# A change to a kernel

A Trainium2 kernel in Tile. Each change is traced through the code before it is run; then its result is given, and at the end why.

## The inputs

From the reference program:

~~~python
kernel_name = 'mk_conv_seq_d2_conv_nchw512_f4ee38'
~~~

The reference program's inputs, by name, type and shape:

~~~text
x: float32 [8, 512, 32, 32]
L0_conv_gn_weight: float32 [512]
L0_conv_gn_bias: float32 [512]
L0_conv_w_qkv: float32 [1536, 512]
L0_conv_b_qkv: float32 [1536]
L0_conv_w_proj: float32 [512, 512]
L0_conv_b_proj: float32 [512]
L1_conv_gamma: float32 [512]
L1_conv_beta: float32 [512]
L1_conv_q_w: float32 [512, 512]
L1_conv_q_b: float32 [512]
L1_conv_k_w: float32 [512, 512]
L1_conv_k_b: float32 [512]
L1_conv_v_w: float32 [512, 512]
L1_conv_v_b: float32 [512]
L1_conv_p_w: float32 [512, 512]
L1_conv_p_b: float32 [512]
~~~

## The kernel

This version passes the check below. Parts that the changes do not touch are left out, as marked.

~~~python
from contextlib import ExitStack
import concourse.bass as bass
import concourse.tile as tile
from concourse import mybir
from concourse.bass import ds, ts
from concourse.masks import make_identity
from concourse._compat import with_exitstack
F32 = mybir.dt.float32
I32 = mybir.dt.int32
AF = mybir.ActivationFunctionType
ALU = mybir.AluOpType
AX = mybir.AxisListType
# ... lines 13 to 19 stand in the diff
def two_attention_blocks_kernel(
    ctx: ExitStack,
    tc: tile.TileContext,
    x: bass.AP,
# ... lines 24 to 27 left out
):
    nc = tc.nc
    B, C, T = x.shape
    KC = C // P
    HT = T // 2
    NS = T // P
    const = ctx.enter_context(tc.tile_pool(name="const", bufs=1))
    small = ctx.enter_context(tc.tile_pool(name="small", bufs=3))
# ... lines 36 to 43 left out
    def matmul(*args, **kw):
        tc.keep_in_program_order(nc.tensor.matmul(*args, **kw))
    def transpose(*args):
        tc.keep_in_program_order(nc.tensor.transpose(*args))
# ... lines 48 to 54 left out
    dram = ctx.enter_context(tc.tile_pool(name="dram", bufs=1, space=bass.MemoryType.DRAM))
    products = {n: dram.tile([C, C], F32, name=f"product_{n}") for n in "mz"}
    weights = {"q": w[0], "k": w[1], "v": w[2], "p": w[3], **products}
    class GroupNorm:
        def __init__(self, layer, uid, pinned=False, halves=False):
# ... lines 60 to 62 left out
        def half_stats(self, c, half, xh):
            if self.st[c] is None:
                self.st[c] = small.tile([P, 2, 6], F32, tag="bnst", bufs=8, name=f"bnst_{self.uid}_{c}")
            stats = nc.vector.bn_stats(self.st[c][:, half, :], xh)
# ... lines 67 to 70 left out
        def stats(self, c, xt):
# ... lines 72 to 88 left out
        def affine(self, ps):
            self.over_group(ps, self.dv)
            ve = small.tile([P, KC], F32, tag="ve", name=f"ve_{self.uid}")
            nc.vector.tensor_scalar(ve, ps, EPS, None, ALU.add)
            rstd = small.tile([P, KC], F32, tag="rstd", name=f"rstd_{self.uid}")
            nc.gpsimd.tensor_tensor(rstd, ve, mhalf, ALU.pow)
            self.s = small.tile([P, KC], F32, tag="s", bufs=4, name=f"s_{self.uid}")
# ... lines 96 to 98 left out
            self.b = small.tile([P, KC], F32, tag="b", bufs=4, name=f"b_{self.uid}")
            nc.gpsimd.tensor_tensor(self.b, pcols(f"gn_b{self.layer}"), ms, ALU.subtract)
        def apply(self, engine, dst, src, c):
            s, b = self.s[:, c : c + 1], self.b[:, c : c + 1]
            if engine is nc.scalar:
                tc.keep_in_program_order(nc.scalar.activation(dst, src, AF.Identity, bias=b, scale=s))
            else:
                engine.tensor_scalar(dst, src, s, b, ALU.mult, ALU.add)
    def left_sums(lo, hi, s124, add, sub):
        n = len(lo)
        s1, s2, s4 = ([f(j) for j in range(n)] for f in s124)
        a11, a21, a12, a22 = [l[0] for l in lo], [l[1] for l in lo], [h[0] for h in hi], [h[1] for h in hi]
        steps = [lambda j=j: add(s1[j], a21[j], a22[j]) for j in range(n)]
        steps += [lambda j=j: sub(s2[j], s1[j], a11[j]) for j in range(n)]
        steps += [lambda j=j: sub(a21[j], a11[j], a21[j]) for j in range(n)]
        steps += [lambda j=j: sub(s4[j], a12[j], s2[j]) for j in range(n)]
        return {1: a11, 2: a12, 3: s4, 4: a22, 5: s1, 6: s2, 7: a21}, steps
    def right_sums(lo, hi, t124, sub):
        n = len(lo)
        t1, t2, t4 = ([f(j) for j in range(n)] for f in t124)
        b11, b12, b21, b22 = [l[0] for l in lo], [l[1] for l in lo], [h[0] for h in hi], [h[1] for h in hi]
        steps = [lambda j=j: sub(t1[j], b12[j], b11[j]) for j in range(n)]
        steps += [lambda j=j: sub(t2[j], b22[j], t1[j]) for j in range(n)]
        steps += [lambda j=j: sub(b12[j], b22[j], b12[j]) for j in range(n)]
        steps += [lambda j=j: sub(t4[j], b21[j], t2[j]) for j in range(n)]
# ... lines 124 to 129 stand in the diff
        rowpool = ctx.enter_context(tc.tile_pool(name="rows", bufs=3, space=bass.MemoryType.DRAM))
        stretches = B * (2 * KC + 1)
        all_rows = dram.tile([stretches, 2, 4, P], F32, name="all_rows")
        taken = []
        apool = ctx.enter_context(tc.tile_pool(name="kept", bufs=2, space=bass.MemoryType.DRAM))
        spool = ctx.enter_context(tc.tile_pool(name="spill", bufs=2, space=bass.MemoryType.DRAM))
        ps_acc = ctx.enter_context(tc.tile_pool(name="ps_acc", bufs=2, space=bass.MemoryType.PSUM))
        def big_tile(name, shape=(P, T)):
            return big.tile(list(shape), F32, tag="big", name=name)
        def pair_tile(name):
            return big_tile(name, (P, 2, HT))
        def acc_tile(name):
            return ps_acc.tile([P, HT], F32, tag="acc", name=name)
        ps_pools = []
        ps_stack = ctx.enter_context(ExitStack())
        def psum_pools(stage, bufs):
            finish()
            ps_stack.close()
            ps_pools[:] = [
                ps_stack.enter_context(
                    tc.tile_pool(name=f"ps_{stage}_{n}", bufs=bufs, space=bass.MemoryType.PSUM)
                ) for n in "abc"
            ]
        def load_x(b, c, what):
            t = big_tile(f"{what}_{b}_{c}")
            nc.sync.dma_start(t, x[b, c * P : (c + 1) * P, :])
            return t
        background = []
        def run_background(n):
            for _ in range(min(n, len(background))):
                background.pop(0)()
        tail = []
        def finish():
            while tail:
                tail.pop(0)()
        def wino(uid, mm, done, middle=(6, 2, 5, 7), hooks=(), after=(), back=2):
            hooks = list(hooks)
            ps, t1, u2, u3 = {}, {}, {}, {}
            bank = {1: "a", 2: "a", 6: "b", 7: "b", 4: "b", 5: "c", 3: "c"}
            def u_tile(what, i):
                return upool.tile([P, HT], F32, tag=f"{what}{i}", bufs=2 if what == "t" else 1, name=f"{what}{i}_{uid}")
# ... lines 171 to 173 left out
            def step(p):
                n = bank[p]
                for i in range(2):
                    start = (n, i) not in ps
                    if start:
                        ps[n, i] = ps_pools["abc".index(n)].tile([P, HT], F32, tag="ps", name=f"ps{n}{i}_{uid}")
                    mm(p, i, ps[n, i], start)
                    if p == 1:
                        t1[i] = u_tile("t", i)
                        nc.scalar.copy(t1[i], ps["a", i])
                    elif p == 2:
                        done(i, 0, 0, ps["a", i], None)
                    elif p == 6:
                        upper(u2, i, "u")
                    elif p == 7:
                        upper(u3, i, "w")
                        done(i, 1, 1, ps["c", i], u3[i])
                    elif p == 4:
                        done(i, 1, 0, ps["b", i], t1[i])
                    elif p == 3:
                        done(i, 0, 1, ps["c", i], u2[i])
                run_background(back)
                for f in hooks.pop(0) if hooks else ():
# ... lines 197 to 201 left out
            tail.extend([lambda: step(4), lambda: step(3), *after])
        wdram = {n: dram.tile([P, 7, 2, C // 2], F32, name=f"sums_{n}") for n in weights}
        def weight_factors(t):
            return {p: t[:, ORDER.index(p), :, :] for p in range(1, 8)}
        def prepare(n):
# ... lines 207 to 209 left out
            for p, kh, mh in ((1, 0, 0), (7, 0, 1), (4, 1, 1), (2, 1, 0)):
                load = nc.sync.dma_start(f[p], half(kh, mh))
                if n == "v":
                    tc.keep_in_program_order(load)
            _, steps = left_sums(
                [(f[1], f[7])], [(f[2], f[4])], (lambda j: f[5], lambda j: f[6], lambda j: f[3]),
                lambda *a: tc.keep_in_program_order(nc.vector.tensor_add(*a)),
                lambda *a: tc.keep_in_program_order(nc.vector.tensor_sub(*a)),
# ... lines 218 to 224 stand in the diff
                u = wpool.tile([P, 4, 7, P], F32, tag="w", name=f"prepare2_{n}")
                u = [u[:, i, :, :] for i in range(4)]
            else:
                u = [big_tile(f"prepare2_{n}_{i}", (P, 7, P)) for i in range(4)]
# ... lines 229 to 231 left out
            for dst, x, y, op in (
                (s1, a21, a22, ALU.add), (s2, s1, a11, ALU.subtract), (s3, a11, a21, ALU.subtract),
                (s4, a12, s2, ALU.subtract),
            ):
                tc.keep_in_program_order(engine.tensor_tensor(dst, x, y, op))
            for j, f in enumerate((a11, a12, s4, a22, s1, s2, s3)):
# ... lines 238 to 246 left out
        def load_weight(pin=lambda ins: ins):
            if uses:
                n = uses.pop(0)
                t = wpool.tile([P, 7 * C], F32, tag="w", name=f"w_{n[0]}_{len(uses)}")
                if isinstance(n, tuple):
# ... lines 252 to 254 left out
                    pin(nc.sync.dma_start(t, wdram2[n[0]][:, 4 * i : 4 + 3 * i]))
                else:
                    t = t.rearrange("p (i k m) -> p i k m", i=7, k=2)
                    pin(nc.sync.dma_start(t, wdram[n]))
                loaded.append((n, t))
        def weight_part(n):
            name, t = loaded.pop(0)
            assert name == n
            return t
        def weight(n):
            return weight_factors(weight_part(n))
        def image_factors(h, uid, sub=nc.vector.tensor_sub):
            tiles = [pair_tile(f"t{i}_{uid}") for i in (1, 2, 4)]
            halves = lambda t: (t[:, :HT], t[:, HT:])
            return right_sums(
                [halves(t) for t in h[:2]], [halves(t) for t in h[2:]],
                [lambda j, t=t: t[:, j, :] for t in tiles], sub,
            )
        def by_channel(wf, hf, uid, done, **kw):
            def mm(p, i, ps, start):
                for k in range(2):
                    matmul(ps, wf[p][:, k, ts(i, P)], hf[p][k], start=start and k == 0, stop=k == 1, skip_group_check=True)
            wino(uid, mm, done, **kw)
        def by_token(wf, hf, name, **kw):
            out = [big_tile(f"{name}_{j}", (P, 2, C)) for j in range(NS // 2)]
            def mm(p, i, ps, start):
                for jj in range(2):
                    for k in range(2):
                        matmul(
                            ps[:, ts(jj, C // 2)], hf[p][k][:, ts(2 * i + jj, P)], wf[p][:, k, :],
                            start=start and (jj, k) == (0, 0), stop=(jj, k) == (1, 1), skip_group_check=True,
                        )
            def done(i, r, c, ps, u):
                dst = out[2 * c + i][:, :, ts(r, C // 2)]
                src = ps.rearrange("p (a b) -> p a b", a=2)
                if u is None:
                    nc.scalar.copy(dst, src)
                else:
                    nc.vector.tensor_add(dst, src, u.rearrange("p (a b) -> p a b", a=2))
            wino(name, mm, done, **kw)
            return out
        def biased(out, bias):
            def done(i, r, c, ps, u):
                oc = 2 * r + i
                dst = out[oc][:, ts(c, HT)]
                if u is None:
                    nc.scalar.activation(dst, ps, AF.Identity, bias=bias[:, oc : oc + 1])
                else:
                    nc.vector.scalar_tensor_tensor(dst, ps, bias[:, oc : oc + 1], u, ALU.add, ALU.add)
            return done
        def channel_tiles(name):
            return [big_tile(f"{name}_{c}") for c in range(KC)]
        def conv(wf, hf, bias, name, **kw):
            out = channel_tiles(name)
            by_channel(wf, hf, name, biased(out, bias), **kw)
            return out
        def inner_factors(hf, uid, pin=lambda ins: ins, engine=nc.gpsimd):
            f, steps = {}, []
            for p in ORDER:
                t = big_tile(f"inner{p}_{uid}", (P, 4, 2 * P))
                t1, t2, t3, t4 = (t[:, i, :] for i in range(4))
                b11, b12, b21, b22 = (hf[p][k][:, ts(i, 2 * P)] for k in range(2) for i in range(2))
                f[p] = {1: b11, 2: b21, 3: b22, 4: t4, 5: t1, 6: t2, 7: t3}
                def make(engine=engine, ops=((t1, b12, b11), (t2, b22, t1), (t3, b22, b12), (t4, b21, t2))):
                    for dst, x, y in ops:
                        pin(engine.tensor_tensor(dst, x, y, ALU.subtract))
                steps.append(make)
            return f, steps
        def query_factors(f, uid):
            t = big_tile(f"inner_{uid}", (P, 4, 2 * P))
            s1, s2, s3, s4 = (t[:, i, :] for i in range(4))
            a11, a21, a12, a22 = (f[k][:, ts(i, 2 * P)] for k in range(2) for i in range(2))
            for dst, x, y, op in (
                (s1, a21, a22, ALU.add), (s2, s1, a11, ALU.subtract), (s3, a11, a21, ALU.subtract),
                (s4, a12, s2, ALU.subtract),
            ):
                tc.keep_in_program_order(nc.gpsimd.tensor_tensor(dst, x, y, op))
            return {1: a11, 2: a12, 3: s4, 4: a22, 5: s1, 6: s2, 7: s3}
        def inner_steps(uid, parity, k, mm, add, y, x, extra, after7, final, early=()):
# ... lines 334 to 339 left out
            def put(dst, n, at):
                if x is None:
                    (d,) = dst
                    nc.scalar.copy(d, ps[n])
                else:
                    add(dst, ps[n], x(*at))
            def step(j):
                if j == 1:
# ... lines 348 to 350 left out
                    nc.scalar.copy(ps["b"], ps["a"])
                elif j == 6:
                    mm(ps["b"], 6, False)
                    put([keep_tmp("u2", "u")], "b", (0, 1))
                    extra(0, 1, True, False)
                elif j == 2:
# ... lines 357 to 387 left out
        def conv2(n, f, bias, name, hooks=(), after=(), by_tokens=False):
# ... lines 389 to 397 left out
            def add(dst, ps, x):
# ... lines 399 to 408 left out
            def more(dst, x, y, r, cc):
                (d,), (x,), (y,) = (blocks([at], r, cc) for at in (dst, x, y))
                nc.gpsimd.tensor_tensor(d, x, y, ALU.add)
            def biased_half(i, c):
                if bias is not None:
                    for r in range(2):
                        oc = 2 * i + r
                        t = out[oc][:, ts(c, HT)]
                        tc.keep_in_program_order(nc.scalar.activation(t, t, AF.Identity, bias=bias[:, oc : oc + 1]))
            def pair(s, products, y, x, final):
                def written(r, cc):
                    to = blocks(y, r, cc)
                    if s < 3 or bias is None:
# ... lines 422 to 424 left out
                def mm(ps, j, start):
                    for i, p in enumerate(products):
                        wt = w[:, i, j - 1, :]
                        if not by_tokens:
                            matmul(ps[:, i, :], wt, f[p][j], start=start and i == 0, stop=True, skip_group_check=True)
                            continue
                        for h in range(2):
                            matmul(
                                ps[:, i, ts(h, P)], f[p][j][:, ts(h, P)], wt,
                                start=start and (i, h) == (0, 0), stop=True, skip_group_check=True,
                            )
                def extra(r, cc, read, done):
                    if products == (7,):
                        if read:
                            more((0, 1), (0, 1), (1, 1), r, cc)
                        if done:
                            more((1, 1), (1, 0), (1, 1), r, cc)
                inner_steps(
                    f"{name}_{s}", s % 2, len(products), mm, add, written, x and (lambda *at: blocks(x, *at)),
                    extra, hooks.pop(0) if hooks else (), final,
                )
            weights2 = [weight_part((n, 0))]
            pair(0, (1, 5), [(1, 0), (1, 1)], None, [])
            pair(1, (2, 6), [(0, 0), (0, 1)], [(1, 0), (1, 0)], [load_weight, lambda: biased_half(0, 0)])
            weights2.append(weight_part((n, 1)))
# ... lines 450 to 456 stand in the diff
                for i in range(4):
                    matmul(
                        sums[ts(i, 32), t, :, :], ones, totals[t][:, :, ts(i, P)],
                        start=t == 0, stop=t == n - 1, skip_group_check=True,
                    )
            rows = all_rows[len(taken) : len(taken) + n]
            taken.extend(totals)
            line = rpool.tile([P, 2, 2, P], F32, tag="line", bufs=1, name=f"line_{uid}")[:, :n]
            queue = direct or nc.sync
            lines = lambda d: d.rearrange("t j i n -> i (t j) n"), line[0:P:32].rearrange("p t a b -> p (t a) b")
            if direct:
# ... lines 468 to 474 stand in the diff
                flat = lambda t: t.rearrange("t j i n -> (t j i n)").rearrange("(p m) -> p m", p=P)
                queue.dma_start(cols, flat(raw_rows))
                recs = small.tile([P, 16], F32, tag="recs", name=f"recs_{uid}")[:, : n * 8]
                nc.vector.reciprocal(recs, cols)
                queue.dma_start(flat(rows), recs)
            if across:
                r = pair_tile(f"r_{uid}")
                for j in range(2):
                    row = rows[0, j : j + 1].rearrange("j i n -> j (i n)")
                    queue.dma_start(r[:, j, :], row.to_broadcast([P, HT]))
            else:
                r = rpool.tile([P, 2, HT], F32, tag="r", bufs=1, name=f"r_{uid}")[:, :n]
                for j in range(2):
                    row = rows[:, j : j + 1].rearrange("t o i n -> o t (i n)")
                    queue.dma_start(r[ts(j, 64)], row.to_broadcast([64, n, HT]))
            return r
# ... lines 491 to 502 stand in the diff
                            matmul(
# ... lines 504 to 518 stand in the diff
                            matmul(
                                av[ts(j, 64), :], v(s, 2 * hp + j),
# ... lines 521 to 530 stand in the diff
                    nc.scalar.copy(dst, av)
                    totals.append(total)
                    if hp < KC - 1 or store:
                        if tb == 0:
                            continue
                        dst = a[hp].rearrange("p (t n) -> p t n", t=2)
# ... lines 537 to 561 stand in the diff
            def blocks(at, r, cc):
                return [e[at[1], cc, at[0]][:, :, ts(r, 2 * P)]]
            def add(dst, ps, x):
                nc.vector.tensor_add(dst[0], ps, x[0])
            def more(dst, x, y, r, cc):
# ... lines 567 to 582 stand in the diff
                    for i in range(2):
                        matmul(
                            ps[:, i, :], f[p][j][:, ts(i, P)], g2[p][j], start=start and i == 0, stop=True, skip_group_check=True
                        )
                def extra(r, cc, read, written):
                    if p == 6 and written:
                        more((0, 1), (1, 0), (1, 1), r, cc)
                    if p == 7 and written:
                        more((1, 1), (1, 0), (1, 1), r, cc)
                inner_steps(
                    f"{uid}_{s}", s % 2, 2, mm, add, lambda *at: blocks(y, *at), x and (lambda *at: blocks(x, *at)),
# ... lines 594 to 614 stand in the diff
            def mm(p, i, ps, start):
                for k in range(4):
                    matmul(
                        ps, zf[p][k // 2][:, k % 2, ts(i, P)], ef[p][k], start=start and k == 0, stop=k == 3, skip_group_check=True
                    )
            def done(i, row, c, ps, u):
                oc = 2 * row + i
                o = acc_tile(f"o_{uid}_{oc}_{c}") if (row, c) == (1, 1) else ps
                if u is not None:
                    nc.vector.tensor_add(o, ps, u)
                nc.vector.tensor_mul(o, o, r[:, c, :])
                xh = xt[oc][:, ts(c, HT)]
# ... lines 627 to 634 stand in the diff
        def ps_tile(n, name):
            return acc_tile(name) if n == "acc" else ps_pools["abc".index(n)].tile([P, HT], F32, tag="ps", name=name)
        def spread(f, n):
# ... lines 638 to 645 stand in the diff
                for o in range(KC):
                    transpose(pt[o][:, ts(kc, P)], wt[kc][:, ts(o, P)], ident[0])
            spread(lambda o, copy: tc.keep_in_program_order(copy(t[o], pt[o])), KC)
            return t
        def product(lhs, rhs, nm, hooks=(), bank="a"):
            hooks = dict(hooks)
            ts_ = [pair_tile(f"prod{nm}_{h}") for h in range(2)]
            for ic in range(KC):
                ps = ps_tile(bank, f"ps_w{nm}_{ic}")
                for kc in range(KC):
                    matmul(ps, lhs[kc][:, ts(ic, P)], rhs[kc], start=(kc == 0), stop=(kc == KC - 1))
                    if ic * KC + kc in hooks:
                        hooks[ic * KC + kc]()
                nc.scalar.copy(ts_[ic // 2][:, ic % 2, :], ps)
                if ic % 2:
                    nc.sync.dma_start(
                        products[nm][ts(ic // 2, C // 2), :].rearrange("(kc p) o -> p kc o", p=P), ts_[ic // 2]
                    )
        def bias_products(lhs):
            n = len(lhs)
            ps = acc_tile("ps_bias")
            for kc in range(KC):
                for i, (m, vec) in enumerate(lhs):
                    matmul(ps[32 * i : 32 * i + 1, :], pcol(vec, kc), m[kc], start=(kc == 0), stop=(kc == KC - 1))
            row = big_tile("bias_rows")
            rows = dram.tile([n, C], F32, name="bias_rows_dram")
            for i in range(n):
                nc.vector.tensor_copy(row[32 * i : 32 * i + 1, :C], ps[32 * i : 32 * i + 1, :])
            nc.sync.dma_start(rows, row[0 : 32 * n : 32, :C])
            cols = const.tile([P, n, KC], F32, name="bias_cols")
            for i in range(n):
# ... lines 677 to 690 stand in the diff
            hf, steps = image_factors(h0, "h0_0")
            def normed():
                norm.affine(acc_tile("gvar_0_0")[:, :KC])
                for c in range(KC):
                    norm.apply(nc.scalar if c % 2 else nc.gpsimd, h0[c], h0[c], c)
# ... lines 696 to 703 stand in the diff
            for n in "qk":
                background.extend(first[n][1])
            v = by_token(weight_factors(first["v"][0]), hf, "v0_0", middle=(2, 5, 6, 7), back=4)
            finish()
            run_background(len(background))
# ... lines 709 to 711 left out
            background.extend(lambda c=c: norm1.stats(c, x1[c]) for c in range(len(x1)))
            q = conv(weight_factors(first["q"][0]), hf, pcols("bq0"), "q0_0")
            keep2("q", first["q"][0])
            keep2("k", first["k"][0])
            t, steps = prepare("m")
            k = conv(weight_factors(first["k"][0]), hf, pcols("bk0"), "k0_0", hooks=[[], [], [], [], steps])
            finish()
# ... lines 719 to 725 stand in the diff
            keep2("p", p0)
            keep("p", p0)
            bias = bias_products([(wk, "bq1"), (raw_p, "bv1"), (raw_p0, "bv0")])
            product(wv, raw_p, "z", bank="b")
            norm1.affine(acc_tile("gvar_0_1")[:, :KC])
# ... lines 731 to 738 stand in the diff
                ],
            }
            return lambda s, head: v[s // 2][:, s % 2, ts(head, 64)], q, k, norm1, later
# ... lines 742 to 744 left out
        def load_again(b, c, what):
            t = big_tile(f"{what}_{b}_{c}")
            nc.sync.dma_start(t, spills[b][c])
            return t
        def all_background():
            run_background(len(background))
        def begun(load, norm, b, what):
            t = [None] * KC
            def start(c):
                t[c] = load(b, c, what)
# ... lines 755 to 758 left out
        def factors_ahead(h, loads, applies, uid):
            made, hooks = {}, [[] for _ in range(5)]
            def begin():
                for f in loads:
                    f()
                hf, t = image_factors(h, uid)
                made["inner"], inner = inner_factors(hf, uid)
                hooks[1] += applies[:1]
                hooks[2] += [applies[1], inner[0], *t[:2]]
                hooks[3] += [*applies[2:], inner[1], *t[2:4]]
                hooks[4] += [*inner[2:4], lambda: background.extend([*t[4:6], *inner[4:6], *t[6:], inner[6]])]
            hooks[0].append(begin)
            return hooks, made
        def projection(b, af, xt, hooks=()):
            norm = GroupNorm(1, f"1_{b}", pinned=b > 0)
            stats, rest = [], []
            def residual(i, r, c, ps, u):
                oc = 2 * r + i
                xh = xt[oc][:, ts(c, HT)]
                tc.keep_in_program_order(
# ... lines 779 to 790 left out
            def store():
# ... lines 792 to 794 left out
            by_channel(
                weight("p"), af, f"p_{b}", residual, middle=(5, 6, 7, 2), hooks=[[], [], hooks, [], [add_rest]],
                after=[load_weight, store],
            )
            return norm, stats
        def projection2(b, inner, hooks):
# ... lines 801 to 805 left out
            def store():
# ... lines 807 to 809 left out
            stats = [lambda c=c: norm.stats(c, xt[c]) for c in range(KC)]
# ... lines 811 to 844 left out
        def layer1_scores(b, inner, hooks=()):
# ... lines 846 to 848 left out
            gf, gsteps = left_sums(
                [halves(t) for t in g[:2]], [halves(t) for t in g[2:]], [lambda j, t=t: t[:, j, :] for t in stiles],
                lambda *a: tc.keep_in_program_order(nc.vector.tensor_add(*a)),
                lambda *a: tc.keep_in_program_order(nc.vector.tensor_sub(*a)),
            )
            return gf, gsteps
        def layer1_rest(b, inner, gf, gsteps, stats, hooks, ahead):
            first = query_factors(gf[1], f"1_1_{b}")
            total, ef = scores1(inner, gf, gsteps, first, f"1_{b}", stats)
            state = {}
            def sums():
                state["r"] = reciprocals([total], f"1_{b}", True, nc.sync)
            z = by_token(
                weight("z"), hf, f"z1_{b}", hooks=[*hooks, [sums]], back=3,
                after=[load_weight, lambda: background.extend(zsteps)],
# ... lines 864 to 866 left out
            stiles = [big_tile(f"sz{i}_{b}", (P, 2, 2, C // 2)) for i in (1, 2, 4)]
# ... lines 868 to 873 left out
        here = lambda *t: tc.keep_in_program_order(nc.vector.tensor_sub(*t))
        x1, plan = None, {}
        for b in range(B):
            extra = [[] for _ in range(2 * 2 * KC)]
            for i, fs in later.items():
                extra[i] += fs
            later = {}
            last = b + 1 == B
            if b > 0:
                h, uid = x1, f"h1_{b - 1}"
            else:
                h, loads, applies = begun(load_x, norm0, 1, "h0")
                uid = "h0_1"
                for f in loads:
                    f()
                plan = {2 * c + 3: [f] for c, f in enumerate(applies)}
# ... lines 890 to 905 stand in the diff
            psum_pools(f"attention_{b}", 1)
            if last:
                scaled, _ = attention0(b, q, k, v, a, extra)
                for f in steps[4:7]:
# ... lines 910 to 912 left out
                for f in ih:
                    f()
                norm1, stats = projection(b, af, xt, [*scaled, steps[7]])
                gf, gsteps = layer1_scores(b - 1, inner)
                _, _, mean, affine = norm_hooks(norm1, f"1_{b}")
                h, loads, applies = begun(load_again, norm1, b, "h1")
                ahead = [loads, *([f] for f in applies)]
                layer1_rest(b - 1, inner, gf, gsteps, stats, [[], mean, [], affine], ahead)
# ... lines 921 to 928 stand in the diff
                gf, gsteps = layer1_scores(b - 1, inner)
                h, loads, applies = begun(load_x, norm0, b + 1, "h0")
                ahead, made = factors_ahead(h, loads, applies, f"h0_{b + 1}")
                ahead[0][:0], ahead[3][:0] = scaled[:1], scaled[1:]
                layer1_rest(b - 1, inner, gf, gsteps, [], [[]] * 4, ahead)
                v, norm0 = values(b + 1, made["inner"])
                inner = made["inner"]
            else:
                v, norm0 = values(1, inner, [[], [], [], [lambda: [f() for f in scaled]]])
            again = [None] * KC
            def load_a(c):
                again[c] = big_tile(f"again_{b}_{c}")
                nc.sync.dma_start(again[c], kept[c])
            inner_a = {}
            def factors_of_a():
                af, t = image_factors(again, f"a_{b}")
                f, ia = inner_factors(af, f"a_{b}", tc.keep_in_program_order)
                inner_a.update(f)
                for f in (*t[:2], ia[0]):
                    f()
                q_hooks[0] += [ia[1], *t[2:4], ia[2]]
                q_hooks[1] += [ia[3], *t[4:6]]
                q_hooks[3] += [ia[4]]
                p_hooks[0] += [*t[6:], ia[5], ia[6]]
            q_hooks, p_hooks = ([[] for _ in range(4)] for _ in range(2))
            q, k = keys_and_queries(
                b + 1, inner, norm0, [lambda c=c: load_a(c) for c in range(KC)], [factors_of_a], q_hooks
            )
            x1, plan = projection2(b, inner_a, p_hooks)
        hf, steps = image_factors(h, f"h1_{B - 1}")
        inner, sums2 = inner_factors(hf, f"h1_{B - 1}")
        for f in steps + sums2:
            f()
        gf, gsteps = layer1_scores(B - 1, inner)
        layer1_rest(B - 1, inner, gf, gsteps, [], [[]] * 4, ())
        finish()
        assert len(taken) == stretches
        every = big_tile("every_row", (P, stretches * 8))
        nc.sync.dma_start(every, all_rows.rearrange("s j i n -> (s j i n)").rearrange("(p m) -> p m", p=P))
        good = small.tile([P, 2], F32, tag="good", name="good")
        for i, (op, limit, within) in enumerate(
            ((ALU.min, RECIPROCALS_MIN, ALU.is_ge), (ALU.add, RECIPROCALS_MAX, ALU.is_le))
        ):
            extreme = small.tile([P, 1], F32, tag="extreme", name=f"extreme{i}")
            nc.vector.tensor_reduce(extreme, every, AX.X, op)
# ... lines 974 to 978 left out
        nc.vector.tensor_scalar(flag, ps[0:1, 0:1], -1.0, float(P), ALU.mult, ALU.add)
    def general_path(b, ctx):
        imgs = ctx.enter_context(tc.tile_pool(name="gimg", bufs=1))
        qkpool = ctx.enter_context(tc.tile_pool(name="gqka", bufs=1))
        work = ctx.enter_context(tc.tile_pool(name="gwork", bufs=2))
        ps_sc = ctx.enter_context(tc.tile_pool(name="gps_sc", bufs=2, space=bass.MemoryType.PSUM))
        ps_acc = ctx.enter_context(tc.tile_pool(name="gps_acc", bufs=2, space=bass.MemoryType.PSUM))
        wpool = ctx.enter_context(tc.tile_pool(name="gw", bufs=2))
        ident = qkpool.tile([P, P], F32, tag="ident", name="g_ident")
        make_identity(nc, ident)
# ... lines 989 to 993 left out
            return ps_acc.tile([P, HT], F32, tag="acc", name=name)
# ... lines 995 to 1052 left out
        for hp in range(KC):
# ... lines 1054 to 1103 left out
def kernel(**inputs):
# ... lines 1105 to 1108 left out
    B, C, H, W = x.shape
    NH, KC = 8, C // P
# ... lines 1111 to 1131 left out
    args = [nc.dram_tensor(n, a.shape, mybir.dt.from_np(a.dtype), kind="ExternalInput").ap() for n, a in arrays.items()]
    args.append(nc.dram_tensor("out", (B, C, H * W), F32, kind="ExternalOutput").ap())
# ... lines 1134 to 1137 left out
~~~

## The check

Each version is built for the chip and then run in the instruction-level simulator with its race detector on. The run must end, and the outputs must be finite and agree with the reference within bounds. A version can fail by a data race, a semaphore race, a deadlock, NaN or inf, wrong values, a read of memory that it has not written, or a refusal by the build. The simulator fills memory that was never written with NaN and refuses most reads of bytes that still belong to an earlier tile. Tile gives a tile its slot at its first write; tiles of one tag take their slots in the order in which the code first writes them, while other ready work may be reordered; a deadlock over slots is found when the kernel is built. The race detector takes semaphore waits and drains, with what follows from them, as order. Queue order serves between TensorE's matmuls and transposes, except in the row-tile case below; on another engine it does not order a compute instruction's write after an earlier compute instruction's read, whatever the distance. It also counts as data races, when nothing orders them, two engines on one PSUM bank and 32-partition quadrant, reads included; two matmuls from different row tiles of one tiling mode into one bank and quadrant; and two Pool instructions in which different Q7 cores both read or both write the same 16 partitions, the cores being counted from each operand's start partition. A wait on an engine's compute instruction covers its earlier compute instructions. Most reads of SBUF or PSUM bytes last written under another tensor's name are refused, padding included.

## Change 1, to the kernel above

~~~diff
--- before.py
+++ after.py
@@ -13,7 +13,7 @@
 P = 128
 EPS = 1e-5
 ORDER = (1, 5, 2, 6, 7, 3, 4)
-NBIG = 34
+NBIG = 25
 RECIPROCALS_MIN, RECIPROCALS_MAX = 1e-20, 1e20
 PARAMS = ["gn_w0", "gn_b0", "bq0", "bk0", "bv0", "bp0", "gn_w1", "gn_b1", "bq1", "bk1", "bv1", "bp1"]
 @with_exitstack
@@ -124,6 +124,8 @@
         return {1: b11, 2: b21, 3: b22, 4: t4, 5: t1, 6: t2, 7: b12}, steps
     def main_path(ctx):
         big = ctx.enter_context(tc.tile_pool(name="big", bufs=NBIG))
+        epool = ctx.enter_context(tc.tile_pool(name="epool", bufs=1))
+        exps = epool.tile([P, 9, 2, HT], F32, tag="exps", name="exps")
         wpool = ctx.enter_context(tc.tile_pool(name="wpool", bufs=3))
         upool = ctx.enter_context(tc.tile_pool(name="upool", bufs=1))
         rpool = ctx.enter_context(tc.tile_pool(name="rpool", bufs=2))
@@ -218,7 +220,7 @@
             )
             return t, steps
         def keep(n, t):
-            nc.sync.dma_start(wdram[n], t)
+            return nc.sync.dma_start(wdram[n], t)
         wdram2 = {n: dram.tile([P, 7, 7, P], F32, name=f"sums2_{n}") for n in "qkmvp"}
         def keep2(n, t, engine=nc.gpsimd):
             if engine is nc.gpsimd:
@@ -450,7 +452,7 @@
             pair(2, (7,), [(1, 0)], [(0, 1)], [lambda: biased_half(1, 1)])
             pair(3, (3, 4), [(0, 1), (1, 0)], [(0, 1), (1, 0)], [load_weight, *after])
             return out
-        def reciprocals(totals, uid, across, direct=None):
+        def reciprocals(totals, uid, across, direct=None, copy=nc.vector.tensor_copy):
             n = len(totals)
             sums = acc_tile(f"sums_{uid}")[:, : n * 2 * P].rearrange("p (t a b) -> p t a b", t=n, a=2)
             for t in range(n):
@@ -468,7 +470,7 @@
                 nc.vector.reciprocal(line, sums)
                 queue.dma_start(lines[0](rows), lines[1])
             else:
-                nc.vector.tensor_copy(line, sums)
+                copy(line, sums)
                 raw_rows = rowpool.tile([n, 2, 4, P], F32, tag=f"rows{n}", name=f"rows_{uid}")
                 queue.dma_start(lines[0](raw_rows), lines[1])
                 cols = small.tile([P, 16], F32, tag="cols", name=f"cols_{uid}")[:, : n * 8]
@@ -491,12 +493,16 @@
         def attention0(b, q, k, v, a, extra, store=None):
             n = 0
             scaled, totals, behind = [], [], []
+            sums, due = [], {}
+            after_sc, whole = exps[:, 4], lambda lo, hi: exps[:, lo:hi].rearrange("p s j n -> p (j n) s")
             for hp in range(KC):
                 for tb in (0, 1) if hp < KC - 1 or store else (1, 0):
                     uid = f"0_{b}_{hp}_{tb}"
                     total = pair_tile(f"sum_{uid}")
-                    es = []
-                    for s in range(NS):
+                    flat = total.rearrange("p j n -> p (j n)")
+                    stretch = n // NS
+                    es = [exps[:, s + s // 4] for s in range(NS)]
+                    for s, e in enumerate(es):
                         sc = ps_pools[(0, 2, 1)[n % 3]].tile([P, 2, HT], F32, tag="sc", name=f"sc_{uid}_{s}")
                         n += 1
                         for j in range(2):
@@ -504,15 +510,19 @@
                                 sc[:, j, :], k[hp][ts(j, 64), ts(s, P)], q[hp][ts(j, 64), ts(tb, HT)],
                                 start=True, stop=True,
                             )
-                        e = pair_tile(f"e_{uid}_{s}")
                         nc.scalar.activation(e, sc, AF.Exp, scale=(C // 8) ** -0.5)
-                        if s == 1:
+                        if store:
+                            if s == 3:
+                                nc.vector.tensor_reduce(after_sc.rearrange("p j n -> p (j n)"), whole(0, 4), AX.X, ALU.add)
+                            elif s == NS - 1:
+                                nc.vector.tensor_reduce(flat, whole(4, 9), AX.X, ALU.add)
+                        elif s == 1:
                             nc.vector.tensor_add(total, es[0], e)
                         elif s > 1:
                             nc.vector.tensor_add(total, total, e)
-                        es.append(e)
-                    for f in extra.pop(0) if extra else ():
+                    for f in [*sums, *(extra.pop(0) if extra else ())]:
                         f()
+                    sums = []
                     av = acc_tile(f"av_{uid}")
                     for s in range(NS):
                         for j in range(2):
@@ -521,10 +531,10 @@
                                 es[s][:, j, :], start=(s == 0), stop=(s == NS - 1),
                             )
                     after = extra.pop(0) if extra else []
-                    if not (store and hp == KC - 1):
+                    if store:
+                        after = [*after, *due.pop(stretch, ())]
+                    else:
                         after, scaled = [*scaled, *after], []
-                    elif tb == 1:
-                        after, scaled = [*after, *scaled], []
                     for f in after:
                         f()
                     dst = a[hp][:, ts(tb, HT)]
@@ -537,25 +547,28 @@
                     else:
                         dst = dst.rearrange("p (t n) -> p t n", t=1)
                     direct = store is None and (hp, tb) == (KC - 1, 0)
-                    engine = nc.gpsimd if hp == KC - 1 and not direct else nc.vector
+                    engine = nc.gpsimd if store or hp == KC - 1 and not direct else nc.vector
                     scaled = []
                     def scale(hp=hp, dst=dst, totals=totals, uid=uid, direct=direct, engine=engine, scaled=scaled):
-                        r = reciprocals(totals, uid, False, nc.scalar if direct else None)
+                        copy = nc.scalar.copy if store and hp < KC - 1 else nc.vector.tensor_copy
+                        r = reciprocals(totals, uid, False, nc.scalar if direct else None, copy)
                         scaled.append(lambda: tc.keep_in_program_order(engine.tensor_tensor(dst, dst, r, ALU.mult)))
                         if store:
                             scaled.append(lambda: store(hp))
                     totals = []
-                    if store and hp == KC - 1:
+                    if not store:
+                        scale()
+                    elif hp < KC - 1:
+                        sums.append(scale)
+                        due[stretch + 2] = scaled
+                    else:
                         behind.append(scale)
-                    else:
-                        scale()
-            assert not extra
+            assert not extra and not sums and not due
             return scaled, behind
         def scores1(f, gf, gsteps, first, uid, stats):
             scale = C**-0.5
-            e = {(c, cc, r): pair_tile(f"e_{uid}_{c}{cc}{r}") for r in range(2) for c in range(2) for cc in range(2)}
+            e = {(c, cc, r): exps[:, 5 * r + 2 * c + cc] for r in range(2) for c in range(2) for cc in range(2)}
             total = pair_tile(f"sum_{uid}")
-            parts = [pair_tile(f"sum{r}_{uid}") for r in range(2)]
             g2 = {1: first}
             def factors(p):
                 g2[p] = query_factors(gf[p], f"{p}_{uid}")
@@ -567,16 +580,15 @@
                 tc.keep_in_program_order(
                     nc.gpsimd.tensor_tensor(blocks(dst, r, cc)[0], blocks(x, r, cc)[0], blocks(y, r, cc)[0], ALU.add)
                 )
-            def exps(r, c):
+            def exponentials(r, c):
                 for cc in (1, 0):
                     nc.scalar.activation(e[c, cc, r], e[c, cc, r], AF.Exp, scale=scale)
-            def add_up(r, c):
-                on = lambda dst, x, y: lambda: tc.keep_in_program_order(nc.gpsimd.tensor_tensor(dst, x, y, ALU.add))
-                if r == c:
-                    return [on(parts[r], e[c, 0, r], e[c, 1, r])]
+            def add_up(r):
+                every = exps[:, 5 * r : 5 * r + 4].rearrange("p s i n -> p n (s i)")
                 return [
-                    *(on(parts[r], parts[r], e[c, cc, r]) for cc in range(2)),
-                    on(total[:, r, :], parts[r][:, 0, :], parts[r][:, 1, :]),
+                    lambda n=n: tc.keep_in_program_order(
+                        nc.vector.tensor_reduce(total[:, r, ts(n, P)], every[:, ts(n, P), :], AX.X, ALU.add)
+                    ) for n in range(HT // P)
                 ]
             def product(s, p, y, x, before, small, after7=(), final=()):
                 def mm(ps, j, start):
@@ -594,21 +606,20 @@
                     extra, after7, final, [lambda: background.extend(small), *(lambda q=q: factors(q) for q in before)],
                 )
             product(0, 1, (1, 0), None, [2], stats[:3] + gsteps[:2])
-            product(1, 2, (0, 0), (1, 0), [5], gsteps[2:4], (), [lambda: exps(0, 0)])
+            product(1, 2, (0, 0), (1, 0), [5], gsteps[2:4], (), [lambda: exponentials(0, 0)])
             product(2, 5, (1, 1), None, [6, 4], gsteps[4:] + stats[3:5])
             product(3, 6, (1, 0), (1, 0), [7, 3], [])
             product(4, 7, (1, 0), (1, 0), [], stats[5:7])
-            product(5, 3, (0, 1), (0, 1), [], stats[7:10] + add_up(0, 0), [lambda: exps(1, 1)], [lambda: exps(0, 1)])
+            product(5, 3, (0, 1), (0, 1), [], stats[7:10], [lambda: exponentials(1, 1)], [lambda: exponentials(0, 1)])
             product(
-                6, 4, (1, 0), (1, 0), [], stats[10:] + add_up(1, 1) + add_up(0, 1), (),
-                [lambda: exps(1, 0), lambda: background.extend(add_up(1, 0) + steps)],
+                6, 4, (1, 0), (1, 0), [], stats[10:] + add_up(0), (),
+                [lambda: exponentials(1, 0), lambda: background.extend(add_up(1) + steps)],
             )
             t = [[pair_tile(f"t{n}_{uid}_{cc}") for cc in range(2)] for n in (1, 2, 4)]
-            engines = [nc.vector] * 4 + [nc.gpsimd] * 4
             fs, steps = right_sums(
                 [(e[0, cc, 0], e[0, cc, 1]) for cc in range(2)], [(e[1, cc, 0], e[1, cc, 1]) for cc in range(2)],
                 [lambda cc, n=n: t[n][cc] for n in range(3)],
-                lambda *a: engines.pop(0).tensor_tensor(*a, ALU.subtract),
+                lambda *a: tc.keep_in_program_order(nc.gpsimd.tensor_tensor(*a, ALU.subtract)),
             )
             return total, {p: [x[:, i, :] for x in fs[p] for i in range(2)] for p in fs}
         def values1(b, zf, ef, r, xt, uid, hooks):
@@ -627,8 +638,8 @@
                 nc.vector.scalar_tensor_tensor(xh, o, obias[1][:, oc : oc + 1], xh, ALU.add, ALU.add)
                 nc.sync.dma_start(out[b, oc * P : (oc + 1) * P, ts(c, HT)], xh)
             wino(f"av_{uid}", mm, done, middle=(2, 5, 6, 7), hooks=hooks, back=4)
-        def raw(n, i):
-            ts_ = [pair_tile(f"raw{n}_{h}") for h in range(2)]
+        def raw(n, i, slot=None):
+            ts_ = [pair_tile(f"raw{n}_{h}") if slot is None else exps[:, slot + h] for h in range(2)]
             for kc in range(KC):
                 nc.sync.dma_start(ts_[kc // 2][:, kc % 2, :], w[i, ts(kc, P), :])
             return [ts_[kc // 2][:, kc % 2, :] for kc in range(KC)]
@@ -638,8 +649,8 @@
             for i in range(n):
                 f(i, nc.scalar.copy if i % 2 else nc.vector.tensor_copy)
         ident = []
-        def natural(wt, nm, banks):
-            ts_ = [pair_tile(f"nat{nm}_{h}") for h in range(2)]
+        def natural(wt, nm, banks, slot):
+            ts_ = [exps[:, slot + h] for h in range(2)]
             t = [ts_[o // 2][:, o % 2, :] for o in range(KC)]
             pt = [ps_tile(banks[o // 2], f"tr_w{nm}_{o}") for o in range(KC)]
             for kc in range(KC):
@@ -677,14 +688,14 @@
                 nc.sync.dma_start(cols[:, i, :], rows[i].rearrange("(c p) -> p c", p=P))
             return [cols[:, i, :] for i in range(n)]
         def prologue():
-            ident.append(big_tile("ident", (P, P)))
+            ident.append(exps[:, 4, 0, :P])
             make_identity(nc, ident[0])
-            raw_k = raw("k", 5)
-            raw_q = raw("q", 4)
+            raw_k = raw("k", 5, 0)
+            raw_q = raw("q", 4, 2)
             h0 = [load_x(0, c, "h0") for c in range(KC)]
             first = {n: prepare(n) for n in "vqk"}
-            wk = natural(raw_k, "k", ("a", "b"))
-            wq = natural(raw_q, "q", ("c", "acc"))
+            wk = natural(raw_k, "k", ("a", "b"), 5)
+            wq = natural(raw_q, "q", ("c", "acc"), 7)
             norm = GroupNorm(0, "0_0", pinned=True)
             for c in range(KC):
                 norm.stats(c, h0[c])
@@ -696,8 +707,8 @@
             product(
                 wq, wk, "m", {6: lambda: norm.group_mean(acc_tile("gmean_0_0")[:, :KC]), 9: normed},
             )
-            raw_v = raw("v", 6)
-            raw_p = raw("p", 7)
+            raw_v = raw("v", 6, 0)
+            raw_p = raw("p", 7, 2)
             for f in first["v"][1]:
                 f()
             background.extend(steps)
@@ -719,7 +730,7 @@
             p0, p0_steps = prepare("p")
             raw_p0 = raw("p0", 3)
             keep2("m", t)
-            wv = natural(raw_v, "v", "bc")
+            wv = natural(raw_v, "v", "bc", 7)
             norm1.group_mean(acc_tile("gmean_0_1")[:, :KC])
             for f in p0_steps:
                 f()
@@ -731,8 +742,8 @@
             t, steps = prepare("z")
             load = lambda: load_weight(tc.keep_in_program_order)
             later = {
-                1: steps, 2: [lambda: keep("z", t), load, load], 5: [load],
-                12: [
+                3: steps, 4: [lambda: tc.keep_in_program_order(keep("z", t)), load], 8: [load], 12: [
+                    load,
                     lambda: tc.keep_in_program_order(nc.vector.tensor_copy(ubias, bias[0])),
                     lambda: tc.keep_in_program_order(nc.vector.tensor_add(obias[1], bias[1], pcols("bp1"))),
                     lambda: tc.keep_in_program_order(nc.vector.tensor_add(obias[0], bias[2], pcols("bp0"))),
@@ -890,16 +901,15 @@
             for i, fs in plan.items():
                 extra[i] += fs
             a = channel_tiles(f"a0_{b}")
-            hf, t = image_factors(h, uid, here)
+            on_pool = lambda *t: tc.keep_in_program_order(nc.gpsimd.tensor_tensor(*t, ALU.subtract))
+            hf, t = image_factors(h, uid, here if last else on_pool)
             inner, ih = inner_factors(hf, uid, tc.keep_in_program_order)
-            V = nc.vector
             af, steps = image_factors(a, f"a_{b}", here)
             if last:
                 plan = {9: t[:2], 11: t[2:4], 13: [*t[4:6], *steps[:2]], 15: [*t[6:], *steps[2:4]]}
             else:
                 plan = {
-                    9: [*t[:2], lambda: ih[0](V)], 11: [*t[2:4], lambda: ih[1](V), lambda: ih[3](V)],
-                    13: [lambda: ih[2](V)], 15: t[4:],
+                    9: [*t[:2], ih[0]], 11: [*t[2:4], ih[1], ih[3]], 13: [ih[2], *t[4:6], ih[4]], 15: [*t[6:], ih[5]],
                 }
             for i, fs in plan.items():
                 extra[i] += fs
@@ -921,8 +931,7 @@
                 break
             kept = apool.tile([KC, P, T], F32, tag="kept", name=f"kept_{b}")
             scaled, behind = attention0(b, q, k, v, a, extra, lambda hp: nc.sync.dma_start(kept[hp], a[hp]))
-            for f in ih[4:]:
-                f()
+            ih[6]()
             psum_pools(f"products_{b}", 2)
             tail.extend(behind)
             if b > 0:
~~~

### Trace

1. The hunks, in order.
- `NBIG` falls from 34 to 25 slots of tag "big".
- New pool `epool` holds one tile `exps` [P, 9, 2, HT].
- `keep` returns its DMA.
- `reciprocals` takes a `copy` engine for `line` from PSUM `sums`.
- `attention0`: `es` becomes slots of `exps`; with `store`, two `tensor_reduce` replace the adds; `scale` and `scaled` are deferred through `sums` and `due`; the multiply moves to GpSimd.
- `scores1`: `e` moves into `exps`, `parts` goes, `add_up` becomes VectorE reduces, the `right_sums` steps all run on GpSimd.
- `raw`, `natural`, `ident` move into `exps`.
- `later` hooks move: 1 to 3, 2 to 4, loads at 4, 8, 12.
- `t` and `ih` steps move to GpSimd for images that are not last.

2. Sizes. The name gives C = 512, so KC = 4. `es` uses `s + s // 4` in nine slots and `whole(4, 9)`, which fits NS = 8, T = 1024, HT = 512. A big slot is 1024 × 4 = 4096 bytes per partition. Nine slots freed are 36864 bytes; `exps` is 9 × 2 × 512 × 4 = 36864 bytes. SBUF use is unchanged, and no PSUM tile is added.

3. Prologue slots. `raw_k` takes 0 and 1, `raw_q` 2 and 3, `ident` part of 4, `wk` 5 and 6, `wq` 7 and 8. Does a reload destroy live data? `raw_v` (0, 1) and `raw_p` (2, 3) are traced after both `natural` calls, the readers of `raw_k` and `raw_q`. `wv` takes 7 and 8 after `product(wq, wk, "m")`. `wk` is still whole for `bias_products([(wk, "bq1"), ...])`, because nothing writes 5 and 6 in between. `raw("p0", 3)` keeps `slot=None` and stays in "big". All these readers, and the last `transpose` with `ident[0]` printed in `main_path`, come before `attention0` first writes `exps`; `general_path` builds its own `ident`. Tile tracks write-after-read through the tile's access history, so the reload DMAs wait on the transposes.

4. Sums with `store`. `es` slots are 0, 1, 2, 3, 5, 6, 7, 8. At s = 3 the reduce reads `whole(0, 4)`, shape [128, 1024, 4], all written by the four Exp activations, and writes all of slot 4 through `after_sc`. At s = 7 it reads slots 4 to 8 and writes `flat`. The total is the sum of eight terms, as before. Slot 4 is written in full before its first read in each stretch, so the unwritten part beside `ident` is never read. The reduced dim steps 1024 elements, inside the 9216-element row and below the 32768 at which the Trainium skill, SBUF — State Buffer, says the step field fails. Without `store` the adds remain and slot 4 is unused.

5. Reuse of `es` across stretches. The Exp of stretch k+1, s = 0, overwrites slot 0, which the `av` matmuls and the reduce of stretch k read; these are traced earlier on the same tile, so the write gets its waits. The waits point backward in trace order and take no pool slot. Correct values follow.

6. Deferred scaling with `store`. `stretch = n // NS` is read before `n` grows, so it runs 0 to 7 with hp = stretch // 2. At tb = 0 the loop does `continue`; at stretches 1, 3, 5 `scale` goes into `sums` and `due[3]`, `due[5]`, `due[7]` hold the same list object that `scale` fills. `scale` runs in stretches 2, 4, 6 before `av`; the multiply and `store(hp)` run in 3, 5, 7. Is `r` (bufs=1) overwritten before its reader is traced? Write in 2, read in 3, write in 4, read in 5, write in 6, read in 7, then `behind` for hp = 3. The alternation holds, and `sums` and `due` are empty at the assert. The returned `scaled` is the hp = 3 list, filled when a later `finish()` runs `behind`, which goes into `tail` after `psum_pools`. `keep[hp]` stores all precede `load_a`.

7. PSUM tag "acc", bufs=2. For b = 0 the order becomes av1, sums, av2, av3, sums. There `sums` needs the slot of av0, and av2 that of av1; both are freed by `nc.scalar.copy(dst, av)` traced earlier. av3 needs the slot of `sums`, freed by `copy(line, sums)`. The ScalarE copy from PSUM is legal and follows the matmuls into `sums`; `av` is another live tile in another bank. The GpSimd multiply has `dst` and `r` in SBUF, both starting at partition 0.

8. `scores1` slots. `5 * r + 2 * c + cc` gives 0 to 3 for r = 0 and 5 to 8 for r = 1. `every[:, ts(n, P), :]` is [128, 128, 8]; the merge `(s i)` is regular, with strides 1024 and 512. `add_up(0)` needs `exponentials(0, 0)` (final of product 1) and `(0, 1)` (final of product 5); it enters `background` in product 6. `add_up(1)` follows `exponentials(1, 0)` in the same list, with `(1, 1)` done in product 5. The hook timing inside `inner_steps` is left out; the old `add_up(0, 1)` had this position. The step `sub(b12[j], b22[j], b12[j])` overwrites `e[0, cc, 1]`, which `add_up(1)` reads; `add_up(1) + steps` traces the reads first, and Tile places the VectorE to GpSimd wait. `ef` is read by `values1` inside `layer1_rest`, ahead of the next `attention0`; the call itself is left out.

9. Moved factor steps. `ih` follows ORDER 1, 5, 2, 6, 7, 3, 4. ih[1] reads t1 (`t[:2]`, hook 9), ih[3] reads t2 (`t[2:4]`, earlier in hook 11), ih[4] reads the in-place b12 (`t[4:6]`, just before it), ih[5] reads b22, ih[6] reads t4 (`t[6:]`, hook 15). ih[0] and ih[2] read b11 and b21. Every input is written first. Operands start at partition 0, so each Q7 core keeps its own 16 partitions. For b = 0 the applies sit at hooks 3, 5, 7, 9 and are added ahead of `t[:2]`.

10. `later`. `keep("z", t)` at hook 4 follows its `steps` at 3. Three loads remain, in the same order. Hook 12 lies within the 16 entries, before any `weight_part` after the attention. The `wpool` occupancy depends on lines left out.

11. Slots of "big". The old peak held eight `e` tiles in attention, and eight `e` plus two `parts` in `scores1`; nine slots are removed. In attention that is one more than freed. The new peak there: q, k, v 12, h 4, a 4, factors 3, totals up to 3 (a pair lives one stretch longer), inner tiles six by hook 15 where the old plan had four. That sum is 32 if every tile stays live. But `q[hp]` and `k[hp]` are released after pair hp, and `a[hp]` is first written in pair hp and released after its store. At stretch 6: q, k 2, v 4, h 4, factors 3, a 2, totals 3, inner 5, giving 23. At stretch 7 one more inner and one more total come against released totals of pair 2, about 24. That is under 25, narrowly. The products phases use no `e` tile in `conv2`, and their live count rests on lines left out.

12. Weighing. No printed line shows a race, stale read or wrong sum. The riskiest new access is the in-place GpSimd write to `e[0, cc, 1]` against the reduces, closed by `add_up(1) + steps`. The open risk is a slot deadlock at 25 slots, possible but not shown. The forecast is a pass.

Verdict before the run: it passes the check (chance of passing: 66 in 100).

### Result

The version deadlocked.

~~~text
DeadlockException: Deadlock detected!
Tile t1_a_0_1685 (needed by I-1695, InstTensorTensor from kernel.py::120) is waiting for a slot of tag 'big' of pool 'big' (bufs=25); all of that tag's slots are held by again_0_0_1605, again_0_1_1607, again_0_2_1609, again_0_3_1611, h0_1_0_725, h0_1_1_727, h0_1_2_729, h0_1_3_731, inner1_h0_1_740, inner2_h0_1_742, inner3_h0_1_745, inner4_h0_1_746, inner5_h0_1_741, inner6_h0_1_743, inner7_h0_1_744, k0_1_0_1528, k0_1_1_1529, k0_1_2_1530, k0_1_3_1531, t2_h0_1_738, t4_h0_1_739, v0_1_0_1323, v0_1_1_1324, v0_1_2_1325, v0_1_3_1326.
Tile w_p_73_1791 (needed by I-1792, InstDMACopy from kernel.py::257) is waiting for a slot of tag 'w' of pool 'wpool' (bufs=3); all of that tag's slots are held by w_p_74_1718, w_q_75_1624, w_q_76_1549.
If the tiles on a line above must be live at the same time, raise bufs= for their tag or give some of them another tag.
  line 1143, in kernel: with tile.TileContext(nc) as tc:
~~~

## Trying a fix

The 25 holders are four each of `again_0`, `h0_1`, `k0_1` and `v0_1`, seven `inner*_h0_1`, plus `t2_h0_1` and `t4_h0_1`. `factors_of_a` asks for `t1_a_0` while `q` still needs the `h0_1` factors. Without `again`, 4 + 4 + 3 + 7 + 4 = 22 are live once `k` is written. Four reloads make 26 until `t1_h0_1` goes. `q`'s own first writes come after `t1_a_0`, so `q` likely cannot finish and free the rest; `w_p_73` waits likewise for `w_q_76`. `NBIG = 25` sets this off: the nine slots moved to `exps`, idle in this phase, are lost to it. Repair must serve this phase from `exps`: four `again`, three `t*_a`, and `inner1`, `inner5`. Raising NBIG would add SBUF instead.

~~~diff
--- before.py
+++ after.py
@@ -266,6 +266,9 @@
         def weight(n):
             return weight_factors(weight_part(n))
-        def image_factors(h, uid, sub=nc.vector.tensor_sub):
-            tiles = [pair_tile(f"t{i}_{uid}") for i in (1, 2, 4)]
+        def image_factors(h, uid, sub=nc.vector.tensor_sub, slot=None):
+            if slot is None:
+                tiles = [pair_tile(f"t{i}_{uid}") for i in (1, 2, 4)]
+            else:
+                tiles = [exps[:, slot + i] for i in range(3)]
             halves = lambda t: (t[:, :HT], t[:, HT:])
             return right_sums(
@@ -311,8 +314,12 @@
             by_channel(wf, hf, name, biased(out, bias), **kw)
             return out
-        def inner_factors(hf, uid, pin=lambda ins: ins, engine=nc.gpsimd):
+        def inner_factors(hf, uid, pin=lambda ins: ins, engine=nc.gpsimd, slots=()):
+            slots = dict(slots)
             f, steps = {}, []
             for p in ORDER:
-                t = big_tile(f"inner{p}_{uid}", (P, 4, 2 * P))
+                if p in slots:
+                    t = exps[:, slots[p]].rearrange("p j n -> p (j n)").rearrange("p (i n) -> p i n", i=4)
+                else:
+                    t = big_tile(f"inner{p}_{uid}", (P, 4, 2 * P))
                 t1, t2, t3, t4 = (t[:, i, :] for i in range(4))
                 b11, b12, b21, b22 = (hf[p][k][:, ts(i, 2 * P)] for k in range(2) for i in range(2))
@@ -947,10 +954,10 @@
             again = [None] * KC
             def load_a(c):
-                again[c] = big_tile(f"again_{b}_{c}")
+                again[c] = exps[:, c].rearrange("p j n -> p (j n)")
                 nc.sync.dma_start(again[c], kept[c])
             inner_a = {}
             def factors_of_a():
-                af, t = image_factors(again, f"a_{b}")
-                f, ia = inner_factors(af, f"a_{b}", tc.keep_in_program_order)
+                af, t = image_factors(again, f"a_{b}", slot=5)
+                f, ia = inner_factors(af, f"a_{b}", tc.keep_in_program_order, slots=((1, 4), (5, 8)))
                 inner_a.update(f)
                 for f in (*t[:2], ia[0]):
~~~

`factors_of_a` now takes no big slot. In `q`'s first pair 22 + 2 outputs + `inner2_a` make 25. Three releases give 22, then two outputs and `inner6_a` make 25 again, and the count falls afterwards. `exps` slots 0 to 8 are each used once, after earlier readers and before the next attention. The count is exact and the projection's residual tiles and the last image's phase rest on left-out lines, so a second slot deadlock is the main risk. Chance of passing: 66 in 100.

The patched version passed the check.

The run confirms that this plan fits 25 slots; it was not run on a chip. The patch cures the fault and keeps `NBIG = 25`. It leaves `wpool` at three slots, so the wait of `w_p_73` only followed from the first one. It adds waits: writes into `exps` here wait for its earlier readers, and the next `attention0` writes `exps` only after the `p` products have read it. The order of `q`'s first writes, and the forecast's counts of 22 and 25, guess at left-out lines. Neither slot group was tested alone.

## Why change 1 failed

The rule comes from the message: tiles of one tag that must be live at the same time cannot outnumber `bufs`. At 34 slots the same lines had nine slots more than the stalled version. Only the phases whose tiles moved to `exps`, among them the prologue, the attention and `scores1`, got slots back.

On a chip. The build stops while the instructions are being ordered, so no program exists and nothing reaches a chip.

The trace in hindsight. Step 11 counted the attention peak, then stopped: "The products phases use no `e` tile in `conv2`, and their live count rests on lines left out." The first half was the warning: such a phase loses nine slots and gains none. The second half holds for the timing of the hooks and for tiles made in left-out lines. The printed call `keys_and_queries(b + 1, inner, norm0, ...)`, with `load_a` and `factors_of_a`, still allows a rough count that reaches the limit before `t1_a_0`. Step 12 called the deadlock "possible but not shown" without that count.

Step 6's `keep[hp]` should read `kept[hp]`. Step 11's sum of 23 at stretch 6 has a false term: `t4` is first written by `t[6:]` at hook 15, in stretch 7, so stretch 6 holds two factor tiles, not three, and the sum is 22. Its "about 24" at stretch 7 is one too many: one more inner tile and one more total against two released totals make 23 from its own 23, and 23 again from 22 with `t4` added.

The patched version lets the idle `exps` serve the phase that had lost the slots.

To carry over. When a change lowers `bufs` of a shared tag because some tiles moved elsewhere, count the live tiles of that tag in every phase, and first in the phases that never held the moved tiles, since those lose slots and gain nothing.
